# A change to a kernel

A Trainium2 kernel in raw Bass for eight cores. Each change is traced through the code before it is run; then its result is given, and at the end why.

## The inputs

The reference program's inputs, by name, type and shape, before any split over the cores:

~~~text
x: float32 [16, 128, 1024]
ctx_4096: float32 [16, 128, 1024]
L0_xattn_Wq: float32 [1024, 1024]
L0_xattn_bq: float32 [1024]
L0_xattn_Wk: float32 [1024, 256]
L0_xattn_bk: float32 [256]
L0_xattn_Wv: float32 [1024, 256]
L0_xattn_bv: float32 [256]
L0_xattn_Wo: float32 [1024, 1024]
L0_xattn_bo: float32 [1024]
L0_ffn_kernel: bool [1024, 1024]
L0_ffn_scale: float32 []
~~~

## The kernel

This version passes the check below.

~~~python
import concourse.bass as bass
from concourse import mybir
F32 = mybir.dt.float32
F32R = mybir.dt.float32r
F16 = mybir.dt.float16
ALU = mybir.AluOpType
ACT = mybir.ActivationFunctionType
AX = mybir.AxisListType.X
N_CORES = 8
N_BATCH = 16
NB = N_BATCH // N_CORES
P = 128
D = 1024
KC = D // P
TOK = NB * P
HD = 32
NKV = 8
G = 4
U4 = P // HD
J = NKV // U4
KV = NKV * HD
HI, LO = 0, 1
TERMS = ((HI, HI), (HI, LO), (LO, HI))
EPS = 1e-5
SOFTMAX_SCALE = float(HD) ** -0.5
P_EXC = 0.8
N_EXC = round(D * P_EXC)
INHIBIT = -4.0
FFN_UP = 256.0
HALF = D // 2
KVX = TOK + 2 * KV
RAW = 6
PR = 4
N_COLS = J * G + J + KV + 1
KB = 1024
WQ_PAIRS = KC // 2
KVX_CUT = TOK + KV
C_BK, C_BV, C_SCALE = J * G, J * G + J, J * G + J + KV
WQ0_AFTER = (6, 7, 7, 7)
def raw_order():
    order = []
    for k in range(KC):
        order += [("kvx", k, 0, KVX_CUT), ("kvx", k, KVX_CUT, KVX)] if k == 0 else [("kvx", k, 0, KVX)]
        order += [("wq", 0, pair) for pair in range(WQ_PAIRS) if WQ0_AFTER[pair] == k]
    order += [("wq", 1, pair) for pair in range(WQ_PAIRS)] + [("wo", k) for k in range(KC)]
    return order
RAW_CHUNKS = raw_order()
C_WQ1 = RAW_CHUNKS.index(("wq", 1, 0))
C_WO = RAW_CHUNKS.index(("wo", 0))
GROUPS = tuple((b, j) for j in range(J) for b in range(NB))
UNITS = tuple((b, j, u) for b, j in GROUPS for u in range(U4))
N_UNIT = len(UNITS)
FFN_COLS = (((0, HALF), (HALF, D)), ((0, HALF), (HALF, D - P), (D - P, D)))
FFN_FIRST = (0, len(FFN_COLS[0]))
N_WARM = 48
SP_STEPS = (
    ("load_x", 0), ("load_raw", 0), ("load_raw", 1), ("load_raw", 2), ("load_raw", 3), ("load_x", 1),
    ("load_raw", 4), ("load_raw", 5), ("load_raw", 6), ("load_raw", 7), ("load_raw", 9), ("load_raw", 8),
    ("load_cols",), ("load_raw", 10), ("load_raw", 11), ("load_raw", 12), ("load_raw", 13), ("load_raw", 14),
    ("load_raw", 15), ("load_raw", 16), ("load_raw", 17), ("load_raw", 18), ("load_raw", 19), ("load_raw", 20),
    ("turn_v",), ("load_raw", 21), ("load_bo",), ("load_raw", 22), ("load_raw", 23), ("load_raw", 24),
    ("store", 0, 0), ("store", 0, 1), ("store", 1, 0), ("store", 1, 1), ("store", 1, 2),)
POOL_STEPS = (
    ("inv_std", 0), ("split_lo", 3, 0, 1), ("inv_std", 1), ("scale_consts",), ("split_lo", 8, 0, 2),
    ("split_lo", 12, 1, 2), ("split_lo", 13, 0, 2), ("split_lo", 14, 1, 2), ("split_lo", 16, 1, 2),
    ("split_lo", 16, 0, 2), ("split_lo", 17, 1, 2), ("normalise", 0), ("normalise", 1), ("normalise", 2),
    ("normalise", 3), ("split_lo", 17, 0, 2), ("split_lo", 19, 0, 2), ("normalise", 4), ("normalise", 5),
    ("normalise", 6), ("normalise", 7), ("split_lo", 18, 0, 2), ("split_lo", 19, 1, 2), ("normalise", 8),
    ("normalise", 9), ("normalise", 10), ("normalise", 11), ("load_ffn",), ("normalise", 12), ("normalise", 13),
    ("normalise", 14), ("normalise", 15), ("add_bo", 0), ("add_bo", 1), ("inv_std", 2), ("inv_std", 3),)
ACT_STEPS = (
    ("split_hi", 0), ("split_hi", 1), ("split_hi", 2), ("split_hi", 3), ("xt_out", 0), ("split_hi", 4),
    ("split_hi", 5), ("split_hi", 6), ("split_hi", 7), ("split_hi", 9), ("split_hi", 8), ("xt_out", 1),
    ("k_out", 0), ("split_hi", 10), ("split_hi", 11), ("k_out", 1), ("split_hi", 12), ("split_hi", 13),
    ("split_hi", 14), ("q_out", 0, 0), ("split_hi", 15), ("q_out", 0, 1), ("q_out", 0, 2), ("split_hi", 16),
    ("q_out", 0, 3), ("split_hi", 17), ("exps", 0), ("exps", 1), ("exps", 2), ("q_out", 1, 0), ("exps", 3),
    ("q_out", 1, 1), ("split_hi", 19), ("split_hi", 18), ("exps", 4), ("exps", 5), ("exps", 6), ("exps", 7),
    ("y_out", 0), ("q_out", 1, 2), ("q_out", 1, 3), ("split_hi", 20), ("exps", 8), ("exps", 9), ("exps", 10),
    ("exps", 11), ("y_out", 1), ("split_hi", 21), ("split_hi", 23), ("exps", 12), ("exps", 13), ("y_out", 2),
    ("split_hi", 22), ("exps", 14), ("split_hi", 24), ("exps", 15), ("y_out", 3), ("x2t_out", 0),
    ("x2t_out", 1),)
DVE_STEPS = (
    ("x_stats", 0), ("x_norm", 0), ("split_lo", 0, 0, 1), ("split_lo", 1, 0, 1), ("split_lo", 2, 0, 1),
    ("x_stats", 1), ("split_lo", 4, 0, 1), ("split_lo", 5, 0, 1), ("x_norm", 1), ("split_lo", 6, 0, 1),
    ("xt_out", 0), ("split_lo", 7, 0, 1), ("split_lo", 9, 0, 1), ("xt_out", 1), ("split_lo", 8, 1, 2),
    ("split_lo", 10, 0, 1), ("split_lo", 11, 1, 2), ("split_lo", 11, 0, 2), ("v_out", 0),
    ("split_lo", 12, 0, 2), ("split_lo", 14, 0, 2), ("split_lo", 15, 0, 2), ("split_lo", 13, 1, 2),
    ("v_out", 1), ("split_lo", 15, 1, 2), ("row_max", 0), ("row_max", 1), ("row_max", 2), ("recip", 0),
    ("row_max", 3), ("recip", 1), ("recip", 2), ("turn_p", 0), ("recip", 3), ("turn_p", 1), ("turn_p", 2),
    ("row_max", 4), ("row_max", 5), ("turn_p", 3), ("recip", 4), ("row_max", 6), ("row_max", 7), ("recip", 5),
    ("split_lo", 18, 1, 2), ("recip", 6), ("turn_p", 4), ("turn_p", 5), ("recip", 7), ("turn_p", 6),
    ("y_out", 0), ("turn_p", 7), ("row_max", 8), ("row_max", 9), ("split_lo", 20, 0, 2), ("recip", 8),
    ("row_max", 10), ("row_max", 11), ("recip", 9), ("split_lo", 20, 1, 2), ("recip", 10), ("turn_p", 8),
    ("turn_p", 9), ("recip", 11), ("y_out", 1), ("turn_p", 10), ("turn_p", 11), ("row_max", 12),
    ("split_lo", 21, 1, 2), ("row_max", 13), ("split_lo", 23, 0, 2), ("recip", 12), ("row_max", 14),
    ("recip", 13), ("split_lo", 21, 0, 2), ("y_out", 2), ("row_max", 15), ("split_lo", 22, 1, 2),
    ("split_lo", 22, 0, 2), ("split_lo", 24, 0, 2), ("recip", 14), ("turn_p", 12), ("recip", 15),
    ("split_lo", 23, 1, 2), ("turn_p", 13), ("turn_p", 14), ("turn_p", 15), ("split_lo", 24, 1, 2),
    ("x2_out", 0, 0), ("y_out", 3), ("x2_out", 0, 1), ("x2_stats", 0), ("x2_norm", 0), ("x2t_out", 0),
    ("x2_out", 1, 0), ("x2_out", 1, 1), ("x2_stats", 1), ("ffn_out", 0, 0), ("x2_norm", 1), ("x2t_out", 1),
    ("ffn_out", 0, 1), ("ffn_out", 1, 0), ("ffn_out", 1, 1), ("ffn_out", 1, 2),)
PE_STEPS = (
    ("transpose_x", 0), ("kv_chunk", 0), ("kv_chunk", 1), ("kv_chunk", 2), ("kv_chunk", 3), ("kv_chunk", 4),
    ("kv_chunk", 5), ("transpose_x", 1), ("kv_chunk", 6), ("kv_chunk", 7), ("q_steps", 0, 2, 0, 1),
    ("q_steps", 0, 1, 0, 1), ("q_steps", 0, 3, 0, 2), ("q_steps", 0, 2, 1, 2), ("q_steps", 0, 1, 1, 3),
    ("q_steps", 0, 3, 2, 3), ("q_steps", 0, 2, 2, 3), ("q_steps", 0, 0, 0, 2), ("q_steps", 0, 3, 3, 4),
    ("q_steps", 0, 0, 2, 5), ("q_steps", 0, 2, 3, 4), ("q_steps", 0, 1, 3, 5), ("q_steps", 0, 2, 4, 5),
    ("q_steps", 0, 0, 5, 7), ("q_steps", 0, 1, 5, 6), ("q_steps", 0, 0, 7, 8), ("q_steps", 0, 1, 6, 7),
    ("q_steps", 0, 2, 5, 6), ("q_steps", 0, 1, 7, 8), ("q_steps", 0, 2, 6, 8), ("q_steps", 0, 3, 4, 8),
    ("scores", 0), ("q_steps", 1, 0, 0, 2), ("q_steps", 1, 1, 0, 2), ("q_steps", 1, 0, 2, 4),
    ("q_steps", 1, 1, 2, 3), ("q_steps", 1, 0, 4, 7), ("q_steps", 1, 1, 3, 5), ("q_steps", 1, 0, 7, 8),
    ("q_steps", 1, 1, 5, 8), ("q_steps", 1, 2, 0, 2), ("scores", 1), ("q_steps", 1, 2, 2, 5),
    ("q_steps", 1, 3, 0, 1), ("q_steps", 1, 2, 5, 6), ("q_steps", 1, 3, 1, 3), ("attend", 0),
    ("q_steps", 1, 2, 6, 7), ("q_steps", 1, 3, 3, 4), ("q_steps", 1, 2, 7, 8), ("q_steps", 1, 3, 4, 8),
    ("scores", 2), ("project", 0, 0, 0, 1), ("attend", 1), ("project", 0, 1, 0, 1), ("project", 0, 0, 1, 2),
    ("project", 0, 1, 1, 2), ("project", 0, 0, 2, 3), ("project", 0, 1, 2, 3), ("scores", 3),
    ("project", 0, 1, 3, 4), ("project", 0, 0, 3, 4), ("attend", 2), ("project", 1, 0, 0, 3),
    ("project", 1, 1, 0, 1), ("project", 0, 1, 4, 5), ("project", 1, 1, 1, 2), ("project", 1, 0, 3, 4),
    ("project", 0, 0, 4, 7), ("project", 0, 1, 5, 6), ("project", 0, 0, 7, 8), ("project", 0, 1, 6, 7),
    ("project", 1, 1, 2, 3), ("attend", 3), ("project", 1, 1, 3, 4), ("project", 0, 1, 7, 8),
    ("project", 1, 1, 4, 5), ("project", 1, 0, 4, 5), ("project", 1, 1, 5, 7), ("project", 1, 0, 5, 7),
    ("transpose_x2", 0), ("project", 1, 0, 7, 8), ("project", 1, 1, 7, 8), ("ffn", 0, 0, 13),
    ("transpose_x2", 1), ("ffn", 0, 13, 16), ("ffn", 1, 0, 24),)
def nth(table, *step):
    at = table.index(step)
    return sum(other[0] == step[0] for other in table[:at + 1])
def wait(engine, semaphore, count):
    if count > 0:
        engine.wait_ge(semaphore, count)
def attention_ffn(nc, kvx, x, wq, cols, wo, bo, ffn_w, out):
    base = (nc.sbuf_base + 31) // 32 * 32
    R_KVX = base
    R_WQ0 = R_KVX + KC * 2 * KVX * 4
    R_WQ1 = R_WQ0 + 32 * KB
    R_XT = R_WQ1 + 32 * KB
    R_QY = R_XT + 16 * KB
    R_X = R_QY + 16 * KB
    R_PT = R_X + 8 * KB
    R_X2 = R_PT + 8 * KB
    R_RAW = R_X2 + 8 * KB
    R_END = R_RAW + RAW * 4 * KB
    def at(name, shape, dtype, offset):
        return nc.alloc_sbuf_tensor_at(name, shape, dtype, offset=offset)
    cursor = [R_END]
    def const(name, shape, dtype):
        size = 4
        for s in shape[1:]:
            size *= s
        t = at(name, shape, dtype, cursor[0])
        cursor[0] += (size + 31) // 32 * 32
        return t
    kvx_s = at("kvx_s", [P, KC, 2, KVX], F32R, R_KVX)
    wq_s = [at(f"wq_s{j}", [P, WQ_PAIRS, 2, 2, G * P], F32R, r) for j, r in enumerate((R_WQ0, R_WQ1))]
    xt = at("xt", [P, KC, 2, TOK], F32R, R_XT)
    qy = at("qy", [P, J, G, 2, TOK], F32R, R_QY)
    q_s = at("q_s", [P, J, G, 2, TOK], F32, R_QY)
    x_norm_s = [at(f"x_norm{b}", [P, D], F32, R_X + b * 4 * KB) for b in range(NB)]
    pr = [at(f"pr{i}", [P, G, P], F32, R_X + i * 2 * KB) for i in range(PR)]
    pt = [at(f"pt{i}", [P, U4, G, P], F32, r) for i, r in enumerate((R_PT, R_KVX + 40 * KB))]
    raw = [at(f"raw{i}", [P, D], F32, R_RAW + i * 4 * KB) for i in range(RAW)]
    kvx_raw = [at(f"kvx_raw{k}", [P, KVX], F32, R_WQ1 + k * KVX * 4) for k in range(KC)]
    WO_A = 5
    wo_a = at("wo_a", [P, WO_A, 2, D], F32R, R_KVX)
    wo_b = at("wo_b", [P, KC - WO_A, 2, D], F32R, R_WQ0)
    ffn_s = at("ffn_s", [P, KC, D], F16, R_WQ1 + 16 * KB)
    x2 = [at(f"x2_{b}", [P, D], F32, R_X2 + b * 4 * KB) for b in range(NB)]
    xn2 = [at(f"xn2_{b}", [P, D], F32, R_WQ1 + (8 + b * 4) * KB) for b in range(NB)]
    bo_s = at("bo_s", [P, D], F32, R_WQ0 + 24 * KB)
    xnt = [at(f"xnt{b}", [P, 2, KC, P], F16, R_XT + b * 4 * KB) for b in range(NB)]
    v_s = const("v_s", [P, NB, KV], F32)
    v_turned = const("v_turned", [P, U4 - 1, NB, KV], F32)
    k_s = const("k_s", [P, J, TOK], F32)
    ident = const("ident", [P, P], F32)
    cols_s = const("cols_s", [P, N_COLS], F32)
    scale_d = const("scale_d", [P, 1], F32)
    minus_half = const("minus_half", [P, 1], F32)
    st = const("st", [P, 2, 6], F32)
    mv = [const(f"mv{i}", [P, 2], F32) for i in range(2)]
    ve = [const(f"ve{i}", [P, 1], F32) for i in range(2)]
    rstd = [const(f"rstd{i}", [P, 1], F32) for i in range(2)]
    bq_d = const("bq_d", [P, J * G], F32)
    rstd_inh = [const(f"rstd_inh{i}", [P, 1], F32) for i in range(2)]
    nb = [const(f"nb{i}", [P, G], F32) for i in range(U4)]
    sums = [const(f"sums{i}", [P, G], F32) for i in range(2)]
    rsum = [const(f"rsum{i}", [P, G], F32) for i in range(2)]
    assert cursor[0] <= nc.sbuf_usable_end, (cursor[0], nc.sbuf_usable_end)
    y_banks = nc.alloc_psum_tensor("bank6", [P, 2, HALF], F32)
    bank = [nc.alloc_psum_tensor(f"bank{i}", [P, HALF], F32)[:, :] for i in range(6)] + [
        y_banks[:, i, :] for i in range(2)]
    k_bank, v_bank, x_t = bank[0:2], bank[2:4], bank[6:8]
    q_bank = [bank[4:8], [bank[4], bank[5], bank[4], bank[5]]]
    score = bank[0:U4]
    o_bank = [[bank[4], bank[5]], [bank[0], bank[1]]]
    x2t_bank = [[bank[2], bank[3]], [bank[6], bank[7]]]
    ffn_bank = [[bank[4], bank[5]], [bank[2], bank[3], bank[0]]]
    def sem(name):
        return nc.alloc_semaphore(name)
    kvx_loaded = [sem(f"kvx_loaded{i}") for i in range(KC + 1)]
    raw_loaded = [sem(f"raw_loaded{i}") for i in range(RAW)]
    x_loaded = [sem(f"x_loaded{b}") for b in range(NB)]
    out_stored = [sem(f"out_stored{b}") for b in range(NB)]
    const_loaded, bo_loaded, ffn_loaded = sem("const_loaded"), sem("bo_loaded"), sem("ffn_loaded")
    const_made = sem("const_made")
    raw_hi, raw_lo_dve, raw_lo_pool = sem("raw_hi"), sem("raw_lo_dve"), sem("raw_lo_pool")
    kv_done, k_ready, v_ready = sem("kv_done"), sem("k_ready"), sem("v_ready")
    ln_stat, ln_var, ln_ve, ln_rstd, ln_inh = (
        sem("ln_stat"), sem("ln_var"), sem("ln_ve"), sem("ln_rstd"), sem("ln_inh"))
    xn_ready, xt_done, xt_hi, xt_ready = sem("xn_ready"), sem("xt_done"), sem("xt_hi"), sem("xt_ready")
    q_done, q_ready = sem("q_done"), sem("q_ready")
    qk_done, neg_max_ready = sem("qk_done"), sem("neg_max_ready")
    exp_done, rsum_ready, prob_ready = sem("exp_done"), sem("rsum_ready"), sem("prob_ready")
    v_moved, pt_ready, pv_half, pv_done = sem("v_moved"), sem("pt_ready"), sem("pv_half"), sem("pv_done")
    y_hi, y_ready = sem("y_hi"), sem("y_ready")
    xbo_ready, o_done, x2_ready = sem("xbo_ready"), sem("o_done"), sem("x2_ready")
    xn2_ready, x2t_done, x2t_hi, x2t_ready = (
        sem("xn2_ready"), sem("x2t_done"), sem("x2t_hi"), sem("x2t_ready"))
    ffn_done, out_ready = sem("ffn_done"), sem("out_ready")
    N_CONST_MADE = 5
    def raw_part(i, part):
        chunk = RAW_CHUNKS[i]
        if chunk[0] == "kvx":
            _, k, c0, c1 = chunk
            return kvx_s[:, k, part, c0:c1], kvx_raw[k][:, c0:c1]
        slot = raw[slot_use(i) % RAW]
        if chunk[0] == "wq":
            _, j, pair = chunk
            return wq_s[j][:, pair, part, :, :].rearrange("p k c -> p (k c)"), slot[:, :]
        return wo_part(chunk[1], part), slot[:, :]
    def slot_use(i):
        return sum(c[0] != "kvx" for c in RAW_CHUNKS[:i])
    def kvx_count(i):
        return sum(c[0] == "kvx" for c in RAW_CHUNKS[:i])
    def slot_chunk(u):
        return [i for i, c in enumerate(RAW_CHUNKS) if c[0] != "kvx"][u]
    def wo_part(k, part):
        return wo_a[:, k, part, :] if k < WO_A else wo_b[:, k - WO_A, part, :]
    def lo_count(table, i, part):
        pieces = [step for step in table if step[0] == "split_lo"]
        return max((n + 1 for n, (_, chunk, h, halves) in enumerate(pieces)
                    if chunk == i and (part is None or halves == 1 or h == part)), default=0)
    def wait_split(engine, *chunks, part=None):
        wait(engine, raw_lo_pool, max(lo_count(POOL_STEPS, i, part) for i in chunks))
        wait(engine, raw_lo_dve, max(lo_count(DVE_STEPS, i, part) for i in chunks))
    def q_count(j, g):
        return j * G + g + 1
    block = nc.Block()
    with block:
        @block.sync
        def _(sp):
            def load_x(b):
                sp.dma_start(x2[b][:, :], x[b * P:(b + 1) * P, :]).then_inc(x_loaded[b], 16)
            def load_cols():
                sp.dma_start(cols_s[:, :], cols).then_inc(const_loaded, 16)
            def load_raw(i):
                if RAW_CHUNKS[i][0] == "kvx":
                    _, k, c0, c1 = RAW_CHUNKS[i]
                    sp.dma_start(kvx_raw[k][:, c0:c1], kvx[k, :, c0:c1]).then_inc(kvx_loaded[kvx_count(i)], 16)
                else:
                    u = slot_use(i)
                    if u >= RAW:
                        wait_split(sp, slot_chunk(u - RAW))
                    src = wq[RAW_CHUNKS[i][1], RAW_CHUNKS[i][2]] if i < C_WO else wo[RAW_CHUNKS[i][1]]
                    sp.dma_start(raw[u % RAW][:, :], src).then_inc(raw_loaded[u % RAW], 16)
            def turn_v():
                sp.wait_ge(v_ready, NB)
                for t in range(1, U4):
                    cut = P - t * HD
                    sp.dma_start(v_turned[0:cut, t - 1, :, :], v_s[P - cut:P, :, :]).then_inc(v_moved, 16)
                    sp.dma_start(v_turned[cut:P, t - 1, :, :], v_s[0:P - cut, :, :]).then_inc(v_moved, 16)
            def load_bo():
                sp.wait_ge(q_done, G)
                sp.dma_start(bo_s[:, :], bo.partition_broadcast(P)).then_inc(bo_loaded, 16)
            def store(b, i):
                c0, c1 = FFN_COLS[b][i]
                sp.wait_ge(out_ready, FFN_FIRST[b] + i + 1)
                sp.dma_start(out[b * P:(b + 1) * P, c0:c1], x2[b][:, c0:c1]).then_inc(out_stored[b], 16)
            for step, *i in SP_STEPS:
                if step == "load_x":
                    load_x(*i)
                elif step == "load_cols":
                    load_cols()
                elif step == "load_raw":
                    load_raw(*i)
                elif step == "turn_v":
                    turn_v()
                elif step == "load_bo":
                    load_bo()
                elif step == "store":
                    store(*i)
            for b in range(NB):
                sp.wait_ge(out_stored[b], len(FFN_COLS[b]) * 16)
        @block.gpsimd
        def _(pool):
            pool.memset(ident[:, :], 0.0).then_inc(const_made, 1)
            pool.memset(minus_half[:, :], -0.5).then_inc(const_made, 1)
            pool.wait_ge(const_made, 2)
            pool.affine_select(out=ident[:, :], in_=ident[:, :], compare_op=ALU.not_equal, fill=1.0,
                               base=0, pattern=[[-1, P]], channel_multiplier=1).then_inc(const_made, 1)
            def inv_std(i):
                pool.wait_ge(ln_ve, i + 1)
                pool.tensor_tensor(rstd[i % NB][:, :], ve[i % NB][:, :], minus_half[:, :],
                                   ALU.pow).then_inc(ln_rstd, 1)
            def split_lo(i, h, halves):
                lo, whole = raw_part(i, LO)
                hi, _ = raw_part(i, HI)
                width = whole.shape[1] // halves
                cols = slice(h * width, (h + 1) * width)
                pool.wait_ge(raw_hi, nth(ACT_STEPS, "split_hi", i))
                pool.tensor_tensor(lo[:, cols], whole[:, cols], hi[:, cols].bitcast(F32),
                                   ALU.subtract).then_inc(raw_lo_pool, 1)
            def scale_consts():
                pool.wait_ge(const_loaded, 16)
                pool.tensor_scalar(scale_d[:, :], cols_s[:, C_SCALE:C_SCALE + 1], 1.0 / FFN_UP, None,
                                   ALU.mult).then_inc(const_made, 1)
                pool.tensor_scalar(bq_d[:, :], cols_s[:, 0:J * G], SOFTMAX_SCALE, None,
                                   ALU.mult).then_inc(const_made, 1)
            def normalise(n):
                pool.wait_ge(rsum_ready, n + 1)
                pool.tensor_tensor(pr[n % PR][:, :, :], pr[n % PR][:, :, :],
                                   rsum[n % 2][:, :].unsqueeze(2).broadcast_to([P, G, P]),
                                   ALU.mult).then_inc(prob_ready, 1)
            def add_bo(b):
                pool.wait_ge(bo_loaded, 16)
                pool.wait_ge(xn_ready, b + 1)
                pool.tensor_tensor(x2[b][:, :], x2[b][:, :], bo_s[:, :], ALU.add).then_inc(xbo_ready, 1)
            def load_ffn():
                pool.wait_ge(q_done, J * G)
                pool.dma_start(ffn_s[:, :, :], ffn_w.rearrange("(k p) n -> p k n", p=P)).then_inc(ffn_loaded, 16)
            for step, *i in POOL_STEPS:
                if step == "split_lo":
                    split_lo(*i)
                elif step == "inv_std":
                    inv_std(*i)
                elif step == "scale_consts":
                    scale_consts()
                elif step == "normalise":
                    normalise(*i)
                elif step == "load_ffn":
                    load_ffn()
                elif step == "add_bo":
                    add_bo(*i)
        @block.scalar
        def _(act):
            def split_hi(i):
                if RAW_CHUNKS[i][0] == "kvx":
                    act.wait_ge(kvx_loaded[kvx_count(i)], 16)
                else:
                    u = slot_use(i)
                    act.wait_ge(raw_loaded[u % RAW], 16 * (u // RAW + 1))
                if i == C_WQ1:
                    wait_split(act, *[c for c in range(C_WQ1) if RAW_CHUNKS[c][0] == "kvx"])
                if i == C_WO:
                    act.wait_ge(kv_done, J + NB)
                if i == C_WO + WO_A:
                    act.wait_ge(q_done, G)
                hi, whole = raw_part(i, HI)
                act.activation(hi, whole, ACT.Copy).then_inc(raw_hi, 1)
            def xt_out(b):
                for r in range(2):
                    act.wait_ge(xt_done, 2 * b + r + 1)
                    act.activation(xt[:, 4 * r:4 * r + 4, HI, b * P:(b + 1) * P],
                                   x_t[r][:, :].rearrange("p (k t) -> p k t", k=4), ACT.Copy).then_inc(xt_hi, 1)
            def k_out(j):
                act.wait_ge(kv_done, j + 1)
                act.wait_ge(const_loaded, 16)
                act.activation(k_s[:, j, :], k_bank[j][:, 0:TOK], ACT.Identity,
                               bias=cols_s[:, C_BK + j:C_BK + j + 1]).then_inc(k_ready, 1)
            def q_out(j, g):
                act.wait_ge(q_done, q_count(j, g))
                act.wait_ge(const_made, N_CONST_MADE)
                m = j * G + g
                act.activation(q_s[:, j, g, HI, :], q_bank[j][g][:, 0:TOK], ACT.Identity,
                               bias=bq_d[:, m:m + 1]).then_inc(q_ready, 1)
            def exps(n):
                act.wait_ge(neg_max_ready, n + 1)
                wait(act, pt_ready, n - PR + 1)
                wait(act, rsum_ready, n - 1)
                for g in range(G):
                    last = act.activation(pr[n % PR][:, g, :], score[n % U4][:, g * P:(g + 1) * P], ACT.Exp,
                                          bias=nb[n % U4][:, g:g + 1],
                                          accum_out=sums[n % 2][:, g:g + 1])
                last.then_inc(exp_done, 1)
            def y_out(grp):
                b, j = GROUPS[grp]
                act.wait_ge(pv_done, grp + 1)
                act.activation(qy[:, j, :, HI, b * P:(b + 1) * P].rearrange("p g (i q) -> p i g q", i=2),
                               y_banks[:, :, 0:2 * P].rearrange("p i (g q) -> p i g q", g=G),
                               ACT.Copy).then_inc(y_hi, 1)
            def x2t_out(b):
                for r in range(2):
                    act.wait_ge(x2t_done, 2 * b + r + 1)
                    act.activation(xnt[b][:, HI, 4 * r:4 * r + 4, :],
                                   x2t_bank[b][r][:, :].rearrange("p (k t) -> p k t", k=4), ACT.Copy,
                                   scale=FFN_UP).then_inc(x2t_hi, 1)
            for step, *i in ACT_STEPS:
                if step == "split_hi":
                    split_hi(*i)
                elif step == "xt_out":
                    xt_out(*i)
                elif step == "k_out":
                    k_out(*i)
                elif step == "q_out":
                    q_out(*i)
                elif step == "exps":
                    exps(*i)
                elif step == "y_out":
                    y_out(*i)
                elif step == "x2t_out":
                    x2t_out(*i)
        @block.vector
        def _(dve):
            def split_lo(i, h, halves):
                lo, whole = raw_part(i, LO)
                hi, _ = raw_part(i, HI)
                width = whole.shape[1] // halves
                cols = slice(h * width, (h + 1) * width)
                dve.wait_ge(raw_hi, nth(ACT_STEPS, "split_hi", i))
                dve.tensor_tensor(lo[:, cols], whole[:, cols], hi[:, cols].bitcast(F32),
                                  ALU.subtract).then_inc(raw_lo_dve, 1)
            def ln_stats(i, src, h):
                if h == 0:
                    wait(dve, ln_var, i)
                dve.bn_stats(st[:, h, :], src[:, h * HALF:(h + 1) * HALF]).then_inc(ln_stat, 1)
            def ln_aggregate(i):
                b = i % NB
                dve.wait_ge(ln_stat, 2 * i + 2)
                dve.bn_aggr(mv[b][:, :], st[:, :, :].rearrange("p a b -> p (a b)")).then_inc(ln_var, 1)
                dve.wait_ge(ln_var, i + 1)
                dve.tensor_scalar(ve[b][:, :], mv[b][:, 1:2], EPS, float(HD) if i < NB else 1.0,
                                  ALU.add, ALU.mult).then_inc(ln_ve, 1)
            def x_stats(b):
                dve.wait_ge(x_loaded[b], 16)
                for h in range(2):
                    ln_stats(b, x2[b], h)
                ln_aggregate(b)
            def x_norm(b):
                dve.wait_ge(ln_rstd, b + 1)
                dve.tensor_scalar(x_norm_s[b][:, :], x2[b][:, :], mv[b][:, 0:1], rstd[b][:, 0:1],
                                  ALU.subtract, ALU.mult).then_inc(xn_ready, 1)
            def xt_out(b):
                for r in range(2):
                    dve.wait_ge(xt_hi, 2 * b + r + 1)
                    dst = xt[:, 4 * r:4 * r + 4, :, b * P:(b + 1) * P]
                    dve.tensor_tensor(dst[:, :, LO, :], x_t[r][:, :].rearrange("p (k t) -> p k t", k=4),
                                      dst[:, :, HI, :].bitcast(F32), ALU.subtract).then_inc(xt_ready, 1)
            def v_out(b):
                dve.wait_ge(const_loaded, 16)
                dve.wait_ge(kv_done, J + b + 1)
                dve.tensor_tensor(v_s[:, b, :], v_bank[b][:, 0:KV], cols_s[:, C_BV:C_BV + KV],
                                  ALU.add).then_inc(v_ready, 1)
            def row_max(n):
                dve.wait_ge(qk_done, n // U4 + 1)
                dve.tensor_reduce(nb[n % U4][:, :], score[n % U4][:, :].rearrange("p (g k) -> p g k", g=G),
                                  AX, ALU.max, negate=True).then_inc(neg_max_ready, 1)
            def recip(n):
                dve.wait_ge(exp_done, n + 1)
                wait(dve, prob_ready, n - 1)
                dve.reciprocal(rsum[n % 2][:, :], sums[n % 2][:, :]).then_inc(rsum_ready, 1)
            def turn_p(n):
                dve.wait_ge(prob_ready, n + 1)
                wait(dve, pv_done, n // U4 - 1)
                dve.transpose(pt[n // U4 % 2][:, n % U4, :, :], pr[n % PR][:, :, :]).then_inc(pt_ready, 1)
            def y_out(grp):
                b, j = GROUPS[grp]
                dve.wait_ge(y_hi, grp + 1)
                hi, lo = (qy[:, j, :, part, b * P:(b + 1) * P].rearrange("p g (i q) -> p i g q", i=2)
                          for part in (HI, LO))
                dve.tensor_tensor(lo, y_banks[:, :, 0:2 * P].rearrange("p i (g q) -> p i g q", g=G),
                                  hi.bitcast(F32), ALU.subtract).then_inc(y_ready, 1)
            def x2_out(b, h):
                dve.wait_ge(o_done, 2 * b + h + 1)
                dve.wait_ge(xbo_ready, b + 1)
                cols = slice(h * HALF, (h + 1) * HALF)
                dve.tensor_tensor(x2[b][:, cols], o_bank[b][h][:, :], x2[b][:, cols],
                                  ALU.add).then_inc(x2_ready, 1)
                dve.wait_ge(x2_ready, 2 * b + h + 1)
                ln_stats(NB + b, x2[b], h)
            def x2_stats(b):
                ln_aggregate(NB + b)
            def x2_norm(b):
                dve.wait_ge(ln_rstd, NB + b + 1)
                dve.tensor_scalar(rstd_inh[b][:, :], rstd[b][:, :], INHIBIT, None, ALU.mult).then_inc(ln_inh, 1)
                dve.tensor_scalar(xn2[b][:, 0:N_EXC], x2[b][:, 0:N_EXC], mv[b][:, 0:1], rstd[b][:, 0:1],
                                  ALU.subtract, ALU.mult)
                dve.wait_ge(ln_inh, b + 1)
                dve.tensor_scalar(xn2[b][:, N_EXC:D], x2[b][:, N_EXC:D], mv[b][:, 0:1], rstd_inh[b][:, 0:1],
                                  ALU.subtract, ALU.mult).then_inc(xn2_ready, 1)
            def x2t_out(b):
                for r in range(2):
                    dve.wait_ge(x2t_hi, 2 * b + r + 1)
                    dve.scalar_tensor_tensor(
                        out=xnt[b][:, LO, 4 * r:4 * r + 4, :],
                        in0=x2t_bank[b][r][:, :].rearrange("p (k t) -> p k t", k=4), scalar=FFN_UP,
                        in1=xnt[b][:, HI, 4 * r:4 * r + 4, :],
                        op0=ALU.mult, op1=ALU.subtract).then_inc(x2t_ready, 1)
            def ffn_out(b, i):
                dve.wait_ge(ffn_done, FFN_FIRST[b] + i + 1)
                c0, c1 = FFN_COLS[b][i]
                cols = slice(c0, c1)
                dve.scalar_tensor_tensor(out=x2[b][:, cols], in0=ffn_bank[b][i][:, 0:c1 - c0], scalar=scale_d[:, 0:1],
                                         in1=x2[b][:, cols], op0=ALU.mult, op1=ALU.add).then_inc(out_ready, 1)
            for step, *i in DVE_STEPS:
                if step == "split_lo":
                    split_lo(*i)
                elif step == "x_stats":
                    x_stats(*i)
                elif step == "x_norm":
                    x_norm(*i)
                elif step == "xt_out":
                    xt_out(*i)
                elif step == "v_out":
                    v_out(*i)
                elif step == "row_max":
                    row_max(*i)
                elif step == "recip":
                    recip(*i)
                elif step == "turn_p":
                    turn_p(*i)
                elif step == "y_out":
                    y_out(*i)
                elif step == "x2_out":
                    x2_out(*i)
                elif step == "x2_stats":
                    x2_stats(*i)
                elif step == "x2_norm":
                    x2_norm(*i)
                elif step == "x2t_out":
                    x2t_out(*i)
                elif step == "ffn_out":
                    ffn_out(*i)
        @block.tensor
        def _(pe):
            def kv_chunk(k):
                keys = RAW_CHUNKS.index(("kvx", k, 0, KVX if k else KVX_CUT))
                values = keys if k else RAW_CHUNKS.index(("kvx", k, KVX_CUT, KVX))
                def k_product(j, w_part, c_part):
                    return pe.matmul(k_bank[j][:, 0:TOK], kvx_s[:, k, w_part, TOK + j * P:TOK + (j + 1) * P],
                                     kvx_s[:, k, c_part, 0:TOK],
                                     start=k == 0 and (w_part, c_part) == TERMS[0],
                                     stop=k == KC - 1 and (w_part, c_part) == TERMS[-1])
                def v_product(b, c_part, w_part):
                    return pe.matmul(v_bank[b][:, 0:KV], kvx_s[:, k, c_part, b * P:(b + 1) * P],
                                     kvx_s[:, k, w_part, TOK + KV:TOK + 2 * KV],
                                     start=k == 0 and (c_part, w_part) == TERMS[0],
                                     stop=k == KC - 1 and (c_part, w_part) == TERMS[-1])
                pe.wait_ge(raw_hi, nth(ACT_STEPS, "split_hi", keys))
                for j in range(J):
                    k_product(j, *TERMS[0])
                if k:
                    for b in range(NB):
                        v_product(b, *TERMS[0])
                wait_split(pe, keys)
                for j in range(J):
                    for term in TERMS[1:]:
                        last = k_product(j, *term)
                    if k == KC - 1:
                        last.then_inc(kv_done, 1)
                if not k:
                    pe.wait_ge(raw_hi, nth(ACT_STEPS, "split_hi", values))
                    for b in range(NB):
                        v_product(b, *TERMS[0])
                    wait_split(pe, values)
                for b in range(NB):
                    for term in TERMS[1:]:
                        last = v_product(b, *term)
                    if k == KC - 1:
                        last.then_inc(kv_done, 1)
            def transpose_x(b):
                pe.wait_ge(xn_ready, b + 1)
                for r in range(2):
                    wait(pe, xt_ready, 2 * (b - 1) + r + 1)
                    for k in range(4):
                        c = 4 * r + k
                        last = pe.transpose(x_t[r][:, k * P:(k + 1) * P], x_norm_s[b][:, c * P:(c + 1) * P],
                                            ident[:, :])
                    last.then_inc(xt_done, 1)
            def q_steps(j, g, k0, k1):
                for k in range(k0, k1):
                    if k == 0 and j == 1:
                        pe.wait_ge(q_ready, q_count(0, g) if g < 2 else q_count(1, g - 2))
                    chunk = RAW_CHUNKS.index(("wq", j, k // 2))
                    xt_half = 2 * NB - 1 + k // 4
                    pe.wait_ge(raw_hi, nth(ACT_STEPS, "split_hi", chunk))
                    for w_part, x_part in TERMS:
                        if j == 0 and k == 0 and g >= 2 and (w_part, x_part) == TERMS[0]:
                            pe.wait_ge(xt_ready, 2 * NB - 1 + g - 2)
                        if j == 0 and k % 4 == 0 and w_part == HI:
                            pe.wait_ge(xt_hi if x_part == HI else xt_ready, xt_half)
                        if w_part == LO:
                            wait_split(pe, chunk, part=k % 2)
                        last = pe.matmul(q_bank[j][g][:, 0:TOK],
                                         wq_s[j][:, k // 2, w_part, k % 2, g * P:(g + 1) * P], xt[:, k, x_part, :],
                                         start=k == 0 and (w_part, x_part) == TERMS[0],
                                         stop=k == KC - 1 and (w_part, x_part) == TERMS[-1])
                    if k == KC - 1:
                        last.then_inc(q_done, 1)
            def scores(grp):
                b, j = GROUPS[grp]
                for g in range(G):
                    pe.wait_ge(q_ready, q_count(j, g))
                    for u in range(U4):
                        rows = slice(u * HD, (u + 1) * HD)
                        if g == 0 and grp == 0:
                            pe.wait_ge(*((k_ready, u + 1) if u < J else (v_ready, u - J + 1)))
                        elif g == 0:
                            pe.wait_ge(exp_done, U4 * (grp - 1) + u + 1)
                        last = pe.matmul(score[u][:, g * P:(g + 1) * P],
                                         q_s[rows, j, g, HI, b * P:(b + 1) * P],
                                         k_s[rows, j, b * P:(b + 1) * P], start=True, stop=True)
                last.then_inc(qk_done, 1)
            def attend(grp):
                b, j = GROUPS[grp]
                pe.wait_ge(pt_ready, U4 * (grp + 1))
                if grp == 0:
                    pe.wait_ge(q_ready, q_count(0, G - 1))
                    pe.wait_ge(v_moved, 16 * 2 * (U4 - 1))
                wait(pe, y_ready, grp)
                for r in range(2):
                    if r == 1:
                        pe.wait_ge(pv_half, grp + 1)
                    for t in range(U4):
                        for h in range(2):
                            i = 2 * h + r
                            rows = slice(i * HD, (i + 1) * HD)
                            keys = (i + t) % U4 * HD
                            for u in range(U4):
                                cols = slice((j * U4 + u) * HD, (j * U4 + u + 1) * HD)
                                v_rows = v_s[rows, b, cols] if t == 0 else v_turned[rows, t - 1, b, cols]
                                y_tile = y_banks[u * HD:(u + 1) * HD, h, 0:2 * P].rearrange("p (g q) -> p g q", g=G)
                                last = pe.matmul(y_tile[:, :, r * HD:(r + 1) * HD], v_rows,
                                                 pt[grp % 2][rows, u, :, keys:keys + HD],
                                                 start=t == 0, stop=t == U4 - 1)
                    last.then_inc(pv_half if r == 0 else pv_done, 1)
            def project(b, h, k0, k1):
                for k in range(k0, k1):
                    j, g = divmod(k, G)
                    if k == 0:
                        if b == 0:
                            pe.wait_ge(q_ready, q_count(1, 2 + h))
                        else:
                            pe.wait_ge(exp_done, N_UNIT - U4 + h + 1)
                    if g == 0:
                        pe.wait_ge(y_hi, GROUPS.index((b, j)) + 1)
                    pe.wait_ge(raw_hi, nth(ACT_STEPS, "split_hi", C_WO + k))
                    for y_part, w_part in TERMS:
                        if w_part == LO:
                            wait_split(pe, C_WO + k, part=h)
                        if g == 0 and y_part == LO:
                            pe.wait_ge(y_ready, GROUPS.index((b, j)) + 1)
                        last = pe.matmul(o_bank[b][h][:, :], qy[:, j, g, y_part, b * P:(b + 1) * P],
                                         wo_part(k, w_part)[:, h * HALF:(h + 1) * HALF],
                                         start=k == 0 and (y_part, w_part) == TERMS[0],
                                         stop=k == KC - 1 and (y_part, w_part) == TERMS[-1])
                    if k == KC - 1:
                        last.then_inc(o_done, 1)
            def transpose_x2(b):
                pe.wait_ge(xn2_ready, b + 1)
                if b == 0:
                    pe.wait_ge(exp_done, N_UNIT)
                else:
                    pe.wait_ge(y_ready, len(GROUPS))
                for r in range(2):
                    for k in range(4):
                        c = 4 * r + k
                        last = pe.transpose(x2t_bank[b][r][:, k * P:(k + 1) * P],
                                            xn2[b][:, c * P:(c + 1) * P], ident[:, :])
                    last.then_inc(x2t_done, 1)
            def ffn(b, s0, s1):
                for s in range(s0, s1):
                    i, k = divmod(s, KC)
                    c0, c1 = FFN_COLS[b][i]
                    if s == 0:
                        pe.wait_ge(ffn_loaded, 16)
                    if k == 0 and b == 0:
                        pe.wait_ge(x2_ready, i + 1)
                    if k == 0 and (b, i) == (1, 2):
                        pe.wait_ge(x2_ready, 2 * b + 1)
                    if s in (0, 4):
                        pe.wait_ge(x2t_ready, 2 * b + s // 4 + 1)
                    for part in (HI, LO):
                        last = pe.matmul(ffn_bank[b][i][:, 0:c1 - c0], xnt[b][:, part, k, :], ffn_s[:, k, c0:c1],
                                         start=k == 0 and part == HI, stop=k == KC - 1 and part == LO)
                    if k == KC - 1:
                        last.then_inc(ffn_done, 1)
            def warm(n):
                for _ in range(n):
                    pe.transpose(x_t[1][:, 0:P], ident[:, :], ident[:, :])
            pe.wait_ge(const_made, 3)
            warm(N_WARM)
            for step, *i in PE_STEPS:
                if step == "warm":
                    warm(*i)
                elif step == "kv_chunk":
                    kv_chunk(*i)
                elif step == "transpose_x":
                    transpose_x(*i)
                elif step == "q_steps":
                    q_steps(*i)
                elif step == "scores":
                    scores(*i)
                elif step == "attend":
                    attend(*i)
                elif step == "project":
                    project(*i)
                elif step == "transpose_x2":
                    transpose_x2(*i)
                elif step == "ffn":
                    ffn(*i)
def kernel(x, ctx_4096, L0_xattn_Wq, L0_xattn_bq, L0_xattn_Wk, L0_xattn_bk, L0_xattn_Wv, L0_xattn_bv,
           L0_xattn_Wo, L0_xattn_bo, L0_ffn_kernel, L0_ffn_scale):
    import numpy as np
    import concourse.bacc as bacc
    from concourse.bass_utils import run_bass_kernel_spmd
    wq = np.asarray(L0_xattn_Wq).reshape(WQ_PAIRS, 2, P, J, U4, G, HD).transpose(3, 0, 2, 1, 5, 4, 6)
    wo = np.asarray(L0_xattn_Wo).reshape(J, U4, G, HD, D).transpose(0, 2, 1, 3, 4)
    bq = np.asarray(L0_xattn_bq).reshape(J, U4, G, HD).transpose(1, 3, 0, 2).reshape(P, J * G)
    bk = np.asarray(L0_xattn_bk).reshape(J, P).T
    wk = np.asarray(L0_xattn_Wk).reshape(KC, P, KV)
    wv = np.asarray(L0_xattn_Wv).reshape(KC, P, KV)
    shared = {
        "wq": wq.reshape(J, WQ_PAIRS, P, D),
        "cols": np.concatenate([bq, bk, np.broadcast_to(np.asarray(L0_xattn_bv), (P, KV)),
                                np.broadcast_to(np.asarray(L0_ffn_scale), (P, 1))], axis=1),
        "wo": wo.reshape(KC, P, D),
        "bo": np.asarray(L0_xattn_bo),
        "ffn_w": np.asarray(L0_ffn_kernel),
    }
    shared = {n: np.ascontiguousarray(a) for n, a in shared.items()}
    x_cores = np.asarray(x).reshape(N_CORES, TOK, D)
    ctx_cores = np.asarray(ctx_4096).reshape(N_CORES, TOK, D)
    in_maps = []
    for core in range(N_CORES):
        ctx_t = ctx_cores[core].T.reshape(KC, P, TOK)
        in_maps.append({"kvx": np.ascontiguousarray(np.concatenate([ctx_t, wk, wv], axis=2)),
                        "x": np.ascontiguousarray(x_cores[core]), **shared})
    nc = bacc.Bacc("TRN2", target_bir_lowering=False, num_devices=1)
    args = [nc.dram_tensor(n, a.shape, mybir.dt.from_np(a.dtype), kind="ExternalInput").ap()
            for n, a in in_maps[0].items()]
    out = nc.dram_tensor("out", (TOK, D), F32, kind="ExternalOutput").ap()
    attention_ffn(nc, *args, out)
    r = run_bass_kernel_spmd(nc, in_maps, core_ids=list(range(N_CORES)))
    return np.concatenate([np.asarray(r.results[c]["out"]) for c in range(N_CORES)]).reshape(N_BATCH, P, D)
~~~

## The check

Each version is built for the chip and then run in the instruction-level simulator with its race detector on. The run must end, and the outputs must be finite and agree with the reference within bounds. A version can fail by a data race, a semaphore race, a deadlock, NaN or inf, wrong values, a read of memory that it has not written, or a refusal by the build. The simulator fills memory that was never written with NaN and refuses most reads of bytes that still belong to an earlier tile.

## Change 1, to the kernel above

~~~diff
--- before.py
+++ after.py
@@ -183,6 +183,7 @@
     nb = [const(f"nb{i}", [P, G], F32) for i in range(U4)]
     sums = [const(f"sums{i}", [P, G], F32) for i in range(2)]
     rsum = [const(f"rsum{i}", [P, G], F32) for i in range(2)]
+    touched_s = [const(f"touched{i}", [HD, 1], F32) for i in range(4)]
     assert cursor[0] <= nc.sbuf_usable_end, (cursor[0], nc.sbuf_usable_end)
     y_banks = nc.alloc_psum_tensor("bank6", [P, 2, HALF], F32)
     bank = [nc.alloc_psum_tensor(f"bank{i}", [P, HALF], F32)[:, :] for i in range(6)] + [
@@ -200,7 +201,7 @@
     x_loaded = [sem(f"x_loaded{b}") for b in range(NB)]
     out_stored = [sem(f"out_stored{b}") for b in range(NB)]
     const_loaded, bo_loaded, ffn_loaded = sem("const_loaded"), sem("bo_loaded"), sem("ffn_loaded")
-    const_made = sem("const_made")
+    const_made, touched = sem("const_made"), sem("touched")
     raw_hi, raw_lo_dve, raw_lo_pool = sem("raw_hi"), sem("raw_lo_dve"), sem("raw_lo_pool")
     kv_done, k_ready, v_ready = sem("kv_done"), sem("k_ready"), sem("v_ready")
     ln_stat, ln_var, ln_ve, ln_rstd, ln_inh = (
@@ -392,6 +393,12 @@
                     act.activation(xnt[b][:, HI, 4 * r:4 * r + 4, :],
                                    x2t_bank[b][r][:, :].rearrange("p (k t) -> p k t", k=4), ACT.Copy,
                                    scale=FFN_UP).then_inc(x2t_hi, 1)
+            def touch():
+                rows = (kvx.rearrange("k (a b) n -> (k a) b n", b=HD), wq.rearrange("j w (a b) n -> (j w a) b n", b=HD),
+                        x.rearrange("(a b) n -> a b n", b=NB * P // HD), wo.rearrange("k (a b) n -> (k a) b n", b=HD))
+                for dst, src in zip(touched_s, rows):
+                    act.dma_start(dst[:, :], src[:, 0, 0:1], allow_slow_non_contiguous=True).then_inc(touched, 16)
+            touch()
             for step, *i in ACT_STEPS:
                 if step == "split_hi":
                     split_hi(*i)
~~~

### Trace

1. The diff, hunk by hunk.
   - `touched_s`: four SBUF tensors `[HD, 1]` = [32, 1] F32, taken from the `const` cursor after `rsum`.
   - `touched`: one new semaphore beside `const_made`.
   - `touch()` in the scalar block: views of `kvx`, `wq`, `x` and `wo`, and four `act.dma_start` calls incrementing `touched` by 16. It is called once, before the `ACT_STEPS` loop.

2. Space. `const` charges 4 bytes per tensor, rounded to 32, so four tensors add 128 bytes.
   - Fixed regions: 48 (KVX: 8·2·768·4 = 49152 bytes) + 32 + 32 + 16 + 16 + 8 + 8 + 8 + 24 = 192 KiB = 196608 bytes.
   - Constants: `v_s` 2048, `v_turned` 6144, `k_s` 2048, `ident` 512, `cols_s` 267·4 = 1068 → 1088, giving 11840. Then `scale_d` 32, `minus_half` 32, `st` 64, `mv` 64, `ve` 64, `rstd` 64, `bq_d` 32, `rstd_inh` 64, `nb` 128, `sums` 64, `rsum` 64, giving 12512.
   - The total goes from 209120 to 209248 above `base`. The Trainium skill's SBUF page gives about 208 KiB usable, 212992 bytes, so 3744 bytes remain less `base`. The exact base is not printed, but only 128 of those bytes are newly needed. The assert follows the new line and so covers it.

3. Do the views have legal shapes?
   - `kvx` is [8, 128, 768]. With b = 32, a = 4 and (k a) = 32. The k step is 128·768 = 4·(32·768), so the merge is one uniform step of 24576 elements.
   - `wq` is [2, 4, 128, 1024]. (j w a) = 2·4·4 = 32, step 32·1024; the w step 128·1024 is 4 of these, and the j step is 4 w steps. It merges.
   - `x` is [256, 1024]. b = 2·128 // 32 = 8, a = 32, step 8192.
   - `wo` is [8, 128, 1024]. (k a) = 32, step 32768.
   - `src[:, 0, 0:1]` is [32, 1] each time, matching `dst[:, :]`. First row 0, middle row 16, last row 31: for `kvx` the last offset is 31·24576 = 761856, below 786432; for `x` it is 253952, below 262144; for `wo` and `wq` it is 1015808, below 1048576. Nothing leaves its tensor.

4. Is the DMA legal on this engine? ACT is a hardware-descriptor issuer, and SP is the only other one here; POOL's DMA is the software kind. The copies go from DRAM to SBUF, F32 to F32: `kvx`, `wq`, `x` and `wo` are already loaded by `sp.dma_start` into F32 tensors, so no cast appears. Each run is 4 bytes, slow but legal, and 32 runs are far below the descriptor limit. The keyword `allow_slow_non_contiguous=True` matches that shape; its builder definition is not printed, a small residual doubt.

5. Can the writes race? Each `touched{i}` has its own 32-byte slot past `rsum`, and nothing else names those bytes. The four destinations differ, and their order does not matter. The DRAM sources are `ExternalInput`, read by SP and never written by the kernel; `out` is separate. Concurrent reads of them conflict with nothing.

6. Could `touched` be misread? Four DMAs share it and climb to 64, the pattern the Trainium skill's DMA page warns of when a wait counts an earlier transfer. Here no instruction waits on it or clears it. No wait can be met by the wrong increment.

7. Could an unwaited DMA break the end of the run? SP's tail waits only for `out_stored`. `touched` is not drained there, but its DMAs are issued before ACT's first `split_hi`, and their results are never consumed. No later instruction reuses their bytes, so late landing has no reader to harm.

8. ACT ordering: `touch()` contains no wait, so it cannot block the `split_hi(0)` that follows. `raw_hi` is incremented only by activations, so `nth(ACT_STEPS, "split_hi", i)` is unchanged, and `touch` is not in the table. DMA completion increments `touched`, not `kvx_loaded` or `raw_loaded`; those counts stay exact.

9. Names: `rows`, `dst` and `src` are local to `touch`; `rows` in `scores` and `attend` is another function's local. The closures `kvx`, `wq`, `x` and `wo` remain the arguments, not rebound in `attention_ffn`. The semaphore `touched` and tensors `touched0`–`touched3` have different names. `zip` pairs four with four. One more semaphore leaves the list below the 256 on the core, of which some are reserved.

10. Weighing. No arithmetic operand or existing wait changes. The riskiest access is the strided 4-byte DMA into `touched_s`; it is closed by `src[:, 0, 0:1]` matching [32, 1] and by its private slot. The residual risk is a builder objection to the keyword or to the unwaited DMAs. The forecast is that the version passes.

Verdict before the run: it passes the check (chance of passing: 94 in 100).

### Result

The version failed with a semaphore race.

~~~text
SemaphoreRace: The program ends on core 0 but no engine of the core is ordered after these semaphore increments. Wait for each on core 0 before the program ends (a plain Pool drain also waits for Pool's own DMAs):
  semaphore $123 touched: Activation (I-268) (incremented it to 16), Activation (I-269) (incremented it to 32), Activation (I-270) (incremented it to 48), Activation (I-271) (incremented it to 64)
~~~

## Trying a fix

Step 7 of the trace looked at this spot, saw that `touched` is not drained at the tail, and wrongly excused it because nothing reads the four tensors. The message asks for more than that: the increments to 16, 32, 48 and 64, issued on Activation as I-268 to I-271, must each be ordered before core 0's program ends. They come from the four `act.dma_start(...).then_inc(touched, 16)` calls in `touch()`, the lines that the change added. No `wait_ge` names `touched`, and SP's tail waits only for `out_stored`. A repair can supply one wait for the full sum, 4 · 16 = 64, which can be met only when all four have landed. SP's tail, beside the waits for `out_stored`, suits it: it delays no work of ACT.

~~~diff
--- before.py
+++ after.py
@@ -291,4 +291,5 @@
             for b in range(NB):
                 sp.wait_ge(out_stored[b], len(FFN_COLS[b]) * 16)
+            sp.wait_ge(touched, len(touched_s) * 16)
         @block.gpsimd
         def _(pool):
~~~

`len(touched_s) * 16` is 64, exactly what the four DMAs add, so the wait is reachable and orders every increment before SP ends. ACT issues them before any wait of its own, so no cycle can form. The new line stands after the loop over `out_stored` and runs once; no other count changes. What remains is a fault that the end-of-program report could have hidden, which the disjoint slots and read-only sources make unlikely. Chance of passing: 96 in 100.

The patched version passed the check.

The run confirms that one wait for the full 64 at SP's tail is enough, and it shows no second fault; the patched version was not run on a chip. The patch cures the fault: SP cannot end until all four DMAs have completed. It adds no order before SP's last wait and keeps every part of the change. The end of the scalar block, after the `ACT_STEPS` loop, would have been another place for the same wait.

## Why change 1 failed

Before the change no such wait was missing: the kernel had no `touched`, and the scalar block issued no DMA.

Whether a chip run would be harmed is unclear. Nothing reads `touched_s` and its bytes are private, so the output would likely be right. The Trainium skill's DMA page says that only the full increment means that the data has landed.

The trace in hindsight. Step 7 went wrong at "late landing has no reader to harm": it assumed that only a reader of the bytes makes an unwaited DMA a fault. Step 6 is true but does not reach the fault: "No wait can be met by the wrong increment" covers a wait that different increments meet, while the check's semaphore race also covers an increment that nothing follows.

The printed code showed the contrast: SP ends with `sp.wait_ge(out_stored[b], len(FFN_COLS[b]) * 16)`, and the new semaphore had no such line until the patched version. Step 10 named "the unwaited DMAs" only as a possible builder objection.

In step 2 the sum itself holds: 196608 + 12512 = 209120, then 209248, leaving 3744 bytes less `base`. The views in step 3 also recount correctly.

To carry over. When a change to a raw Bass kernel adds DMA increments of a semaphore, check that some engine of the core is ordered after each of them before the program ends, even where nothing reads the bytes. For DMAs with a semaphore of their own, a wait for its full count does this.
